# A change to a kernel

A Trainium2 kernel in raw Bass. Each change is traced through the code before it is run; then its result is given, and at the end why.

## The inputs

The reference program's inputs, by name, type and shape:

~~~text
x: float32 [2, 1024, 256]
ctx_768: float32 [2, 64, 192]
L0_xattn_Wq: float32 [256, 256]
L0_xattn_bq: float32 [256]
L0_xattn_Wk: float32 [192, 256]
L0_xattn_bk: float32 [256]
L0_xattn_Wv: float32 [192, 256]
L0_xattn_bv: float32 [256]
L0_xattn_W1: float32 [256, 512]
L0_xattn_b1: float32 [512]
L0_xattn_W2: float32 [512, 256]
L0_xattn_b2: float32 [256]
L0_ffn_wi: float32 [1024, 256]
L0_ffn_bi: float32 [1024]
L0_ffn_wo: float32 [256, 1024]
L0_ffn_bo: float32 [256]
L0_ffn_lora_A: float32 [8, 16, 256]
L0_ffn_lora_B: float32 [8, 1024, 16]
L0_ffn_gate_w: float32 [8, 256]
L0_ffn_gate_b: float32 [8]
L1_xattn_Wq: float32 [256, 256]
L1_xattn_bq: float32 [256]
L1_xattn_Wk: float32 [192, 256]
L1_xattn_bk: float32 [256]
L1_xattn_Wv: float32 [192, 256]
L1_xattn_bv: float32 [256]
L1_ffn_weight: float32 [256, 256]
L1_ffn_disha: float32 [64, 256]
~~~

## The kernel

This version passes the check below. Parts that the changes do not touch are left out, as marked.

~~~python
import numpy as np
import concourse.bass as bass
import concourse.mybir as mybir
F32 = mybir.dt.float32
F32R = mybir.dt.float32r
U32 = mybir.dt.uint32
ALU = mybir.AluOpType
ACT = mybir.ActivationFunctionType
AX = mybir.AxisListType
P = 128
BATCH, SEQ, D = 2, 1024, 256
KEYS, DC = 64, 192
HEADS = 16
HD = D // HEADS
F1 = 512
DFF, EXPERTS, RANK = 1024, 8, 16
T = 256
NT = T // P
NBLK = BATCH * SEQ // T
TURNED = 3
BPB = SEQ // T
KC = D // P
PAIRS = HEADS // 2
PW = 2 * HD
GPC = P // PW
MXW = 2 * HEADS
CK = DC // 2
NF1 = F1 // P
NFF = DFF // P
# ... lines 30 to 33 left out
DPAIRS = PAIRS // 2
NDF = NFF // 2
NDH = NF1 // 2
# ... lines 37 to 39 left out
WIDTHS = {"wq": KC * D, "ga": KC * GA, "w1": KC * F1, "w2": NF1 * D, "lb": DFF, "wi": KC * DFF, "wo": NFF * D}
# ... lines 41 to 43 left out
SY = KEYS + D
SCORE, LINEAR = (0, D), (KEYS, 0)
FIRST = [("ident", P), ("cols", 20), ("kmask", 8), ("pmask", 2), ("order", HEADS)]
# ... lines 47 to 51 left out
BQ, B1, BI, BK0, BK1, BQ1 = 0, 2, 6, 14, 16, 18
def build(nc, io):
    sb = lambda name, shape, dt=F32: nc.alloc_sbuf_tensor(name, [shape[0], int(np.prod(shape[1:]))], dt)
# ... lines 55 to 74 left out
    XTC = pair("xtc", KC, KC * T)
# ... lines 76 to 89 left out
    wh, wl, raw = {}, {}, {}
    for n, width in WIDTHS.items():
        wh[n] = sb(n + "_h", [P, width], F32R)
        at = here()
        wl[n] = sb(n + "_l", [P, width], F32R)
# ... lines 95 to 97 left out
    def views(t, parts):
        out, at = {}, 0
# ... lines 100 to 105 left out
    ident, cols, kmask, pmask, order = (views(first, FIRST)[n] for n, _ in FIRST)
    lanes, b2row, gbrow, eid = (views(kept, KEPT)[n] for n, _ in KEPT)
    nbi = sb("nbi", [P, NFF])
    crow = sb("crow", [P, D])
# ... lines 110 to 115 left out
    v0 = sb("v0", [P, BATCH * D])
# ... lines 117 to 124 left out
    late = sb("late", [P, 2 * D])
    avg = sb("avg", [P, 2])
# ... lines 127 to 132 left out
    wqm = sb("wqm", [P, D])
# ... lines 134 to 137 left out
    XTA = pair("xta", KC, KC * T)
    XT, Q32 = r3(xn1, KC), r3(qs, KC)
    SCALES = scales[:, :].rearrange("p (n t) -> p t n", t=NT)
    QU = pair("qu", KC, KC * T)
    OA = pair("oa", KC, KC * T)
# ... lines 143 to 149 left out
    mx = sb("mx", [P, NT * MXW])
    MX = r3(mx, NT)[:, :, 0:HEADS]
    ex = sb("ex", [P, PAIRS * T])
# ... lines 153 to 161 left out
    gsum, grec, gnum, gate = (sb(n, [P, NT]) for n in ("gsum", "grec", "gnum", "gate"))
# ... lines 163 to 173 left out
    kv0 = temp("kv0", [CK, 2 * D + 2 * BATCH * 2 * KEYS])
    kv1 = temp("kv1", [CK, 2 * 2 * D])
# ... lines 176 to 183 left out
    kt1 = temp("kt1", [P, KC * P])
    CTX, CTXD, WK1, WV1 = 2 * D, 2 * D, 0, 2 * D
# ... lines 186 to 188 left out
    psT, psI, psS, psP = (nc.alloc_psum_tensor(n, [P, 1024], F32) for n in ("psT", "psI", "psS", "psP"))
    T_, I_, S_, P_ = (lambda k, t=t: t[:, 512 * k:512 * k + 512] for t in (psT, psI, psS, psP))
    FIRST_BANKS = (S_(0), S_(1), T_(0), T_(1))
    BANKS = (I_(0), I_(1), S_(0), S_(1))
    TURN, SCORES, ETS = (T_(0), S_(0)), (T_(1), S_(1)), (ET, ET_END)
    as32 = lambda ap: ap.bitcast(F32)
    x_v = io["x"].rearrange("(b p t) d -> b p t d", p=P, t=NT)
    out_v = io["out"].rearrange("(b p t) d -> b p t d", p=P, t=NT)
    S = sem
    block = nc.Block()
    with block:
        @block.sync
        def _(sp):
# ... lines 202 to 226 left out
            def stack_q(b, r, groups=range(GPC)):
                half = (0, 1, 0)[r]
# ... lines 229 to 232 left out
            def keys_out(hl, b):
                sp.wait_ge(S("kd_h" if hl == 0 else "kd_l"), KC)
                at = slice(b * KC * P, (b + 1) * KC * P)
# ... lines 236 to 279 left out
        def _(pe):
            mm = nc.tensor.matmul
# ... lines 282 to 289 left out
            def passes(parts, chunks, pairs, start, stop):
                for a, b in pairs:
                    for i, (out, lhs, rhs) in enumerate(parts):
                        for k, c in enumerate(chunks):
                            last = mm(out, lhs(a, c), rhs(b, c), start=start and (a, b) == pairs[0] and i == 0 and k == 0,
                                      stop=stop and k == len(chunks) - 1, skip_group_check=True)
                return last
            def w(name, m, n=P):
                return lambda a, c: (WH, WL)[a][name][:, c, m:m + n]
            def x_of(halves, lo=0, n=T):
                return lambda a, c: halves[a][:, c, lo:lo + n]
            def transposes(j, b, bank):
                for t in range(NT):
                    pe.wait_ge(S(f"ln{j}_xh"), b * NT + t + 1)
                    for c in range(KC):
                        last = nc.tensor.transpose(bank[:, c * T + t * P:c * T + (t + 1) * P],
                                                   XN[j][:, t, c * P:(c + 1) * P], ident)
                last.then_inc(S(f"ln{j}_T"), 1)
            def split_in(j, b):
                pe.wait_ge(S(f"ln{j}_l"), b + 1)
            def a_queries(b, bank=P_(0)):
                if b == 0:
                    pe.wait_ge(S("lo_w"), 1)
                elif b == 1:
                    pe.wait_ge(S("mx"), NT)
                else:
                    pe.wait_ge(S("o32"), (b - 1) * KC + 1)
                if b == TURNED:
                    pe.wait_ge(S("centred"), 6)
                parts = [(bank[:, m * T:(m + 1) * T], w("wq", m * P), x_of(XTA)) for m in range(KC)]
                pe.wait_ge(S("ln1_h"), b + 1)
                passes(parts, range(KC), ((0, 0), (1, 0)), True, False)
                pe.wait_ge(S("ln1_l"), b + 1)
                passes(parts, range(KC), ((0, 1),), False, True).then_inc(S("q_ps"), 1)
            def a_row_scores(b, t, bank=S_):
                if t == 0:
                    pe.wait_ge(S("qh"), (b + 1) * KC)
                    if b == 0:
# ... lines 328 to 339 stand in the diff
                    last = mm(bank(m), QU[0][:, m, t * P:(t + 1) * P], KB[:, b // BPB * KC + m, :], start=True, stop=True)
                last.then_inc(S("row_sc"), 1)
            def row_scores(b):
                pe.wait_ge(S("qh"), (b + 1) * KC)
# ... lines 344 to 350 stand in the diff
                            rows, at = slice(PW * g, PW * g + PW), t * T + m * P
                            last = mm(FIRST_BANKS[g][:, at:at + P], QU[0][rows, m, t * P:(t + 1) * P],
                                      KB[rows, b // BPB * KC + m, g * P:(g + 1) * P], start=True, stop=True)
                last.then_inc(S("row_sc"), NT)
            def a_max_transposes(b):
                pe.wait_ge(S("mx"), (b + 1) * NT)
                pe.wait_ge(S("x1"), b)
                nc.tensor.transpose(P_(1)[0:NT * MXW, 0:P], mx[:, :], ident).then_inc(S("mxT_ps"), 1)
            def first_max_transposes():
                pe.wait_ge(S("mx"), NT)
                pe.wait_ge(S("consts"), 2)
                for t in range(NT):
                    for g in range(GPC):
                        last = mm(P_(1)[PW * g:PW * g + PW, t * P:(t + 1) * P], mx[:, t * MXW:(t + 1) * MXW], ident,
                                  start=True, stop=True)
                last.then_inc(S("mxT_ps"), 1)
            def first_scores(pairs):
                for x, y in pairs:
# ... lines 369 to 374 stand in the diff
                            pe.wait_ge(S("ql"), m + 1)
                        for g in range(GPC):
                            rows = slice(PW * g, PW * g + PW)
                            mm(FIRST_BANKS[g][:, m * T:(m + 1) * T], (kd_h, kd_l)[x][rows, m * P:(m + 1) * P],
                               QU[y][rows, m, :], start=m == 0 and (x, y) == (0, 0), stop=False, skip_group_check=True)
            def first_scores_less_maxima():
                pe.wait_ge(S("tables"), BATCH + 1)
                pe.wait_ge(S("mstack"), NT)
                for m in range(KC):
                    for g in range(GPC):
                        rows = slice(PW * g, PW * g + PW)
                        last = mm(FIRST_BANKS[g][:, m * T:(m + 1) * T], heads[rows, m * P:(m + 1) * P],
# ... lines 387 to 394 stand in the diff
                        pe.wait_ge(S("tables"), b // BPB + 1)
                    for r in range(3):
                        pe.wait_ge(S(f"qstack{r}"), b * 16 * GPC)
                    pe.wait_ge(S("mstack"), (b + 1) * NT)
                if d >= 2:
                    pe.wait_ge(S("ex"), b * DPAIRS + d - 1)
                for k in range(2):
                    last = mm(S_(d % 2)[:, k * T:(k + 1) * T], KS[:, b // BPB * PAIRS + 2 * d + k, :],
                              QS[:, 2 * d + k, :], start=True, stop=True)
                last.then_inc(S("sc"), 1)
# ... lines 405 to 414 left out
            def a_attend(b):
                if b == BPB:
                    pe.wait_ge(S("v0_ready"), 3)
                at = b // BPB * D
                for c in range(PAIRS):
                    if c % 2 == 0:
                        pe.wait_ge(S("ex"), b * DPAIRS + c // 2 + 1)
                    m, g = c // GPC, c % GPC
                    for odd in range(2):
                        keys = slice(odd * KEYS, (odd + 1) * KEYS)
# ... lines 425 to 434 stand in the diff
                if u == 0:
                    pe.wait_ge(S("ol"), (b + 1) * KC)
                passes(parts, range(KC), ((0, 1),), False, True).then_inc(S("hs_ps"), 1)
            def a_out(b, half):
                if b == 0 and half == 0:
                    pe.wait_ge(S("lo_wp"), 1)
                parts = [(P_(1)[:, t * D:(t + 1) * D], x_of(HS, t * P, P), w("w2", 0, D)) for t in range(NT)]
                pe.wait_ge(S("hsh"), b * NDH + half + 1)
                passes(parts, range(2 * half, 2 * half + 2), ((0, 0), (0, 1)), half == 0, False)
                if half == 0:
                    return
                pe.wait_ge(S("hsl"), (b + 1) * NDH)
# ... lines 447 to 453 stand in the diff
                pe.wait_ge(S("ln2_h"), b + 1)
                passes(parts, range(KC), ((0, 0), (0, 1)), True, False)
                pe.wait_ge(S("ln2_l"), b + 1)
                passes(parts, range(KC), ((1, 0),), False, True).then_inc(S("ga_ps"), 1)
            def f_lora_transposes(b):
                pe.wait_ge(S("am"), b + 1)
                for k in range(2 * NT):
                    last = nc.tensor.transpose(P_(0)[:, k * P:(k + 1) * P], am[:, k * P:(k + 1) * P], ident)
                last.then_inc(S("amT"), 1)
            def f_base(b, u, bank=None):
# ... lines 464 to 469 left out
                if bank is None:
                    bank = I_(u % 2)
# ... lines 472 to 476 left out
            def f_lora(b, u, which, signal, bank=None):
                bank = I_(u % 2) if bank is None else bank
                for k in range(2):
                    f = 2 * u + k
                    for q, (x, y) in enumerate(((0, 0), (1, 0), (0, 1))):
                        last = mm(bank[:, k * T:(k + 1) * T], (WH, WL)[x]["lb"][:, 0, f * P:(f + 1) * P],
                                  AT[y][:, which, :], start=False, stop=q == 2, skip_group_check=True)
                last.then_inc(S(signal), 1)
# ... lines 485 to 491 stand in the diff
                pe.wait_ge(S("r1"), b * NDF + u + 1)
                f_lora(b, u, 1, "second_ps", bank)
# ... lines 494 to 500 stand in the diff
                    passes(part, range(NFF), ((0, 0), (0, 1)), t == 0, False)
                if low:
                    pe.wait_ge(S("hidl"), (b + 1) * NDF)
                    last = passes(part, range(NFF), ((1, 0),), False, True)
# ... lines 505 to 523 left out
            def c_transpose(b):
                pe.wait_ge(S("y"), (b + 1) * NT)
                pe.wait_ge(S("ex1"), b + 1)
                nc.tensor.transpose(T_(1)[:, 0:P], sc1[:, :], ident).then_inc(S("ex1T"), 1)
            def c_attend(b):
# ... lines 529 to 531 left out
                at = b // BPB * 2
                for t in range(NT):
                    rows = slice(t * KEYS, (t + 1) * KEYS)
                    for q, (x, y_) in enumerate(((0, 0), (1, 0), (0, 1))):
# ... lines 536 to 542 stand in the diff
                        last = nc.tensor.transpose(T_(0)[:, (b * KC + c) * P:(b * KC + c + 1) * P],
                                                   v1[:, b * D + c * P:b * D + (c + 1) * P], ident)
# ... lines 545 to 550 stand in the diff
                              stop=c == KC - 1)
                last.then_inc(S("gw_mean"), 1)
            def fold_values():
                pe.wait_ge(S("v1t"), 1)
                pe.wait_ge(S("gw"), 1)
                for b in range(BATCH):
                    for c in range(KC):
# ... lines 558 to 570 stand in the diff
                    for k in range(2):
                        last = mm(I_(0)[:, m * P:(m + 1) * P], a1[:, k * D + m * P:k * D + (m + 1) * P],
                                  a1[:, CTX + k * P:CTX + (k + 1) * P], start=k == 0, stop=k == 1)
                last.then_inc(S("kt0_ps"), 1)
            def values(out, w_at, b):
                for k in range(2):
                    o = CTXD + k * 2 * P + b * P
                    last = mm(out, kv0[:, o:o + P], w_at[:, k * D:(k + 1) * D], start=k == 0, stop=k == 1)
# ... lines 579 to 592 stand in the diff
                for m in range(KC):
                    for k in range(2):
# ... lines 595 to 606 stand in the diff
                for m in range(KC):
# ... lines 608 to 613 stand in the diff
                last.then_inc(S("g_ps"), 1)
# ... lines 615 to 619 left out
            def last_f_out(b):
                def high(t, u):
                    pe.wait_ge(S("hidh"), b * NDF + u + 1)
                    for c in range(2):
                        for f in (2 * u, 2 * u + 1):
                            mm(P_(t)[:, 0:D], HH[:, f, t * P:(t + 1) * P], (WH, WL)[c]["wo"][:, f, :],
                               start=c == 0 and f == 0, stop=False, skip_group_check=True)
                def low(t, chunks=range(NFF)):
                    for f in chunks:
                        if f % 2 == 0:
                            pe.wait_ge(S("hidl"), b * NDF + f // 2 + 1)
                        last = mm(P_(t)[:, 0:D], HL[:, f, t * P:(t + 1) * P], WH["wo"][:, f, :], start=False,
                                  stop=f == NFF - 1, skip_group_check=True)
                    if f == NFF - 1:
                        last.then_inc(S("x2_ps"), 1)
# ... lines 635 to 648 left out
            def filler(bank, count):
                for _ in range(count):
                    mm(bank[:, 0:T], zeros[:, 0:P], zeros[:, :], start=True, stop=True)
# ... lines 652 to 668 left out
            def end(b):
                for t in range(NT):
                    parts = [(SCORES[t][:, 0:SY], x_of(XTC, t * P, P), folded_weights(b))]
# ... lines 672 to 674 left out
                    passes(parts, range(KC), ((1, 0),), False, True).then_inc(S("sc1_ps"), 1)
# ... lines 676 to 678 left out
                at = b // BPB * 2
                for t in range(NT):
                    pe.wait_ge(S("el"), b + t + 1)
                    for q, (x, y_) in enumerate(((0, 0), (1, 0), (0, 1))):
                        last = mm(P_(t), ETS[t][x][0:KEYS, 0, :], VV[y_][0:KEYS, at:at + 2, :], start=q == 0, stop=q == 2)
# ... lines 684 to 701 stand in the diff
                    if A_:
                        a_scores(a, 3)
                    f_second(f, 0)
                    if A_:
# ... lines 706 to 762 left out
                elif F_:
                    c_turn(f)
            def opening():
# ... lines 766 to 816 stand in the diff
            drain(NBLK - 1, NBLK - 2)
            end(NBLK - 1)
        @block.scalar
        def _(act):
            A = nc.scalar.activation
            def first_maxima():
                act.wait_ge(S("mxT_ps"), 1)
                A(mxs[:, :], P_(1)[:, 0:T], ACT.Identity).then_inc(S("mstack"), NT)
            def first_exps(m):
                act.wait_ge(S("sc"), DPAIRS)
# ... lines 827 to 835 left out
            def high(j, b, dst, bank):
                act.wait_ge(S(f"ln{j}_T"), b + 1)
                A(dst[0], bank.rearrange("p (c n) -> p c n", c=KC), ACT.Identity).then_inc(S(f"ln{j}_h"), 1)
            def across_high(b):
                act.wait_ge(S("xt_in"), (b - TURNED + 1) * 16)
                act.wait_ge(S("q_ps"), b)
                A(XTA[0], XT, ACT.Identity).then_inc(S("ln1_h"), 1)
            def centred_high():
                act.wait_ge(S("q_ps"), TURNED)
                act.wait_ge(S("centred"), 4)
                A(wh["wq"][:, :], qs[:, :], ACT.Identity).then_inc(S("centred"), 1)
            def queries(b):
# ... lines 848 to 854 stand in the diff
                    A(QU[0][:, m, :], src, ACT.Identity, bias=cols[:, BQ + m:BQ + m + 1]).then_inc(S("qh"), 1)
            def maxima(b):
                act.wait_ge(S("mxT_ps"), b + 1)
                for t in range(NT):
                    A(QS[3 * PW:SROWS, :, t * P:(t + 1) * P],
                      P_(1)[t * MXW:t * MXW + HEADS, 0:P].unsqueeze(1).broadcast_to([HEADS, PAIRS, P]),
                      ACT.Identity).then_inc(S("mstack"), 1)
            def exps(b, d):
                act.wait_ge(S("sc"), b * DPAIRS + d + 1)
                A(EX[:, 2 * d:2 * d + 2, :], S_(d % 2).rearrange("p (k n) -> p k n", k=2), ACT.Exp,
                  scale=SCALE).then_inc(S("ex"), 1)
# ... lines 866 to 884 left out
            def lora_high(b):
                act.wait_ge(S("amT"), b + 1)
                A(AT[0], P_(0).rearrange("p (c n) -> p c n", c=2), ACT.Identity).then_inc(S("ath"), 1)
            def first_relu(b, u, bank=None):
                bank = I_(u % 2) if bank is None else bank
# ... lines 890 to 919 left out
            def high_weights(n, k=0, parts=1):
                act.wait_ge(S("ld_" + n), 16)
                at = slice(k * WIDTHS[n] // parts, (k + 1) * WIDTHS[n] // parts)
                A(wh[n][:, at], raw[n][:, at], ACT.Identity).then_inc(S("hi_w"), 1)
# ... lines 924 to 938 left out
            def end(b):
# ... lines 940 to 948 left out
                at = LINEAR[b // BPB]
# ... lines 950 to 960 left out
                A(XN[2][:, 0, :], P_(0)[:, D:2 * D], ACT.Identity, scale=rec1[:, 0:1]).then_inc(S("zs"), 1)
                act.wait_ge(S("x4"), b + 1)
# ... lines 963 to 974 stand in the diff
                    act.wait_ge(S("v1"), 1)
                    A(VV[0][:, 0:2 * BATCH:2, :], r3(v1, BATCH), ACT.Identity).then_inc(S("vv_h"), 1)
                if F_:
# ... lines 978 to 1041 left out
            def opening():
                high_weights("wq")
                act.wait_ge(S("kt0_ps"), 1)
                act.wait_ge(S("ld_first"), 16)
                for m in range(KC):
                    A(kt0_h[:, m * P:(m + 1) * P], I_(0)[:, m * P:(m + 1) * P], ACT.Identity,
                      bias=cols[:, BK0 + m:BK0 + m + 1]).then_inc(S("kt0_h"), 1)
                normalise(1, 0, x_of_block(0))
                high(1, 0, XTA, T_(1))
# ... lines 1051 to 1063 stand in the diff
                hidden_high(0, 0)
                hidden(0, 1)
                hidden_high(0, 1)
# ... lines 1067 to 1076 stand in the diff
                      I_(0)[:, 0:KC * P].rearrange("p (c b k) -> p c b k", c=KC, b=BATCH)[:, :, b, :],
                      ACT.Identity).then_inc(S("g_in"), 1)
# ... lines 1079 to 1085 stand in the diff
            drain(NBLK - 1, NBLK - 2)
            end(NBLK - 1)
        @block.vector
        def _(dve):
# ... lines 1090 to 1094 left out
            def statistics(j, b, src):
                for t in range(NT):
                    V.bn_stats(r3(lnst[j][0], NT)[:, t, :], src[:, t, :]).then_inc(S(f"ln{j}_st"), 1)
# ... lines 1098 to 1107 left out
            def low(j, b, dst, bank):
                dve.wait_ge(S(f"ln{j}_h"), b + 1)
                V.tensor_tensor(dst[1], bank.rearrange("p (c n) -> p c n", c=KC), as32(dst[0]), SUB).then_inc(
                    S(f"ln{j}_l"), 1)
            def queries_scaled(b):
# ... lines 1113 to 1115 left out
                for m in range(KC):
                    V.tensor_tensor(Q32[:, m, :].rearrange("p (t n) -> p t n", t=NT),
                                    P_(0)[:, m * T:(m + 1) * T].rearrange("p (t n) -> p t n", t=NT), SCALES,
                                    MULT).then_inc(S("q32"), 1)
            def centred_low():
                dve.wait_ge(S("centred"), 5)
                V.tensor_tensor(wl["wq"][:, :], qs[:, :], as32(wh["wq"][:, :]), SUB).then_inc(S("centred"), 1)
            def queries_low(b):
# ... lines 1124 to 1131 stand in the diff
                dve.wait_ge(S("row_sc"), b * NT + t + 1)
                if b == 0:
                    V.reduce_max(MX[:, t, :], ps[:, :].rearrange("p (h k) -> p h k", h=HEADS), AX.X).then_inc(S("mx"), 1)
                    return
                V.reduce_max(MX[:, t, :].rearrange("p (g m j) -> p m g j", g=GPC, m=KC),
                             ps[:, :].rearrange("p (m g j k) -> p m g j k", m=KC, g=GPC, j=2), AX.X).then_inc(S("mx"), 1)
            def heads_max(b, half, ps):
                dve.wait_ge(S("row_sc"), (b + 1) * NT)
                V.reduce_max(MX[:, :, half * 8:half * 8 + 8].rearrange("p t (g h) -> p t g h", g=2),
                             ps[:, :].rearrange("p (g t h k) -> p t g h k", g=2, t=NT, h=4), AX.X).then_inc(S("mx"), 1)
# ... lines 1142 to 1168 left out
            def first_residual(b):
# ... lines 1170 to 1173 left out
                V.tensor_tensor(xmid[:, :], P_(1), xr[:, :], ADD).then_inc(S("x1"), 1)
            def experts(b):
                lg3, srt3, idx3, idxf3 = (r3(t, NT) for t in (lg, srt, idx, idxf))
                ga3 = P_(0).rearrange("p (t n) -> p t n", t=NT)
                dve.wait_ge(S("ga_ps"), b + 1)
# ... lines 1179 to 1185 stand in the diff
                V.tensor_tensor(r3(srtd, NT), srt3, srt3[:, :, 0:1].broadcast_to([P, NT, EXPERTS]), SUB).then_inc(
                    S("srtd"), 1)
                for t in range(NT):
                    V.max_index(idx3[:, t, :], srt3[:, t, :], lg3[:, t, :]).then_inc(S("idx"), 1)
# ... lines 1190 to 1211 left out
            def hidden_sum(b, u, bank=None):
                bank = I_(u % 2) if bank is None else bank
# ... lines 1214 to 1225 left out
            def weights_shift(b):
                dve.wait_ge(S("ln3_rs"), b + 1)
                at = SCORE[b // BPB]
# ... lines 1229 to 1281 left out
            def tile_low(j, b, t, dst):
                dve.wait_ge(S(f"ln{j}_h"), b + t + 1)
                part = slice(t * P, (t + 1) * P)
                V.tensor_tensor(dst[1][:, :, part], TURN[t][:, 0:KC * P].rearrange("p (c n) -> p c n", c=KC),
                                as32(dst[0][:, :, part]), SUB).then_inc(S(f"ln{j}_l"), 1)
            def end(b):
# ... lines 1288 to 1301 left out
                at = SCORE[b // BPB]
# ... lines 1303 to 1335 left out
            def body(a, f, c, h):
                A_, F_, C_, H_ = (v is not None for v in (a, f, c, h))
# ... lines 1338 to 1416 left out
            def low_weights(n, k=0, parts=1):
                dve.wait_ge(S("hi_w"), HIGH_ORDER.index(f"wi{k}" if n == "wi" else n) + 1)
                at = slice(k * WIDTHS[n] // parts, (k + 1) * WIDTHS[n] // parts)
                V.tensor_tensor(wl[n][:, at], raw[n][:, at], as32(wh[n][:, at]), SUB).then_inc(S("lo_w"), 1)
            def diagonal(kd, kt, signal):
                for m in range(KC):
                    V.tensor_tensor(
                        kd[:, :].rearrange("p (b m h k) -> p b m h k", b=BATCH, m=KC, h=2)[:, :, m],
# ... lines 1425 to 1434 stand in the diff
                    dve.wait_ge(S("v0_ready"), 1)
                    V.tensor_tensor(v0z[:, :], v0[:, at], vmask, MULT).then_inc(S("v0_ready"), 1)
            def attended_low(b, m):
                dve.wait_ge(S("oh"), b * KC + m + 1)
                V.tensor_tensor(OA[1][:, m, :], O32[:, m, :], as32(OA[0][:, m, :]), SUB).then_inc(S("ol"), 1)
            def hidden_low(b, u):
                dve.wait_ge(S("hsh"), b * NDH + u + 1)
                two = slice(2 * u, 2 * u + 2)
                V.tensor_tensor(HS[1][:, two, :], HS32[:, two, :], as32(HS[0][:, two, :]), SUB).then_inc(S("hsl"), 1)
            def keys_of_second():
                dve.wait_ge(S("kt1_ps"), 1)
                V.tensor_tensor(r3(kt1, KC), T_(0)[:, 0:KC * P].rearrange("p (m n) -> p m n", m=KC),
# ... lines 1447 to 1459 stand in the diff
            V.memset(mx[:, :], 0.0).then_inc(S("consts"), 1)
            V.memset(zeros[:, :], 0.0).then_inc(S("consts"), 1)
            V.memset(mhalf[:, :], -0.5).then_inc(S("consts"), 1)
            def opening():
                dve.wait_ge(S("x_in"), 16)
                norm_stats(1, 0, x_of_block(0))
                low_weights("wq")
                dve.wait_ge(S("kt0_h"), KC)
                for m in range(KC):
                    V.scalar_tensor_tensor(out=kt0_l[:, m * P:(m + 1) * P], in0=I_(0)[:, m * P:(m + 1) * P],
# ... lines 1470 to 1487 stand in the diff
                norm_stats(1, 1, x_of_block(1))
# ... lines 1489 to 1511 stand in the diff
                dve.wait_ge(S("nbi"), 1)
            opening()
# ... lines 1514 to 1518 left out
        def _(pool):
# ... lines 1520 to 1532 left out
                G_.tensor_tensor(OA[1][:, m, :], O32[:, m, :], as32(OA[0][:, m, :]), ALU.subtract).then_inc(S("ol"), 1)
# ... lines 1534 to 1562 left out
                G_.tensor_tensor(qs[:, :], as32(wh["wq"][:, :]), as32(wl["wq"][:, :]), ALU.add).then_inc(S("centred"), 1)
# ... lines 1564 to 1591 left out
                inverse(4, 1)
            def body(a, f, c, h):
# ... lines 1594 to 1599 stand in the diff
                    gated(f)
                    sum_low(f, 0)
# ... lines 1602 to 1627 left out
            def low_weights(n, k, parts):
                pool.wait_ge(S("hi_w"), HIGH_ORDER.index(f"wi{k}" if n == "wi" else n) + 1)
                at = slice(k * WIDTHS[n] // parts, (k + 1) * WIDTHS[n] // parts)
                G_.tensor_tensor(wl[n][:, at], raw[n][:, at], as32(wh[n][:, at]), ALU.subtract).then_inc(S("lo_wp"), 1)
# ... lines 1632 to 1643 left out
            def opening():
# ... lines 1645 to 1650 left out
                pool.wait_ge(S("ld_vrows"), 16)
# ... lines 1652 to 1657 left out
                pool.wait_ge(S("kt0_h"), KC)
# ... lines 1659 to 1664 stand in the diff
                pool.wait_ge(S("ld_wc"), 16)
# ... lines 1666 to 1672 stand in the diff
            drain(NBLK - 1, NBLK - 2)
            end(NBLK - 1)
IN = ["x", "xt", "a1", "first", "kept", "wq", "kv0", "vrows", "kv1", "passing", "w1", "w2", "ga", "lb", "late", "wi", "wo",
# ... lines 1676 to 1740 left out
~~~

## The check

Each version is built for the chip and then run in the instruction-level simulator with its race detector on. The run must end, and the outputs must be finite and agree with the reference within bounds. A version can fail by a data race, a semaphore race, a deadlock, NaN or inf, wrong values, a read of memory that it has not written, or a refusal by the build. The simulator fills memory that was never written with NaN and refuses most reads of bytes that still belong to an earlier tile. The race detector takes semaphore waits and drains, with what follows from them, as order. Queue order serves between TensorE's matmuls and transposes, except in the row-tile case below; on another engine it does not order a compute instruction's write after an earlier compute instruction's read, whatever the distance. It also counts as data races, when nothing orders them, two engines on one PSUM bank and 32-partition quadrant, reads included; two matmuls from different row tiles of one tiling mode into one bank and quadrant; and two Pool instructions in which different Q7 cores both read or both write the same 16 partitions, the cores being counted from each operand's start partition. A wait on an engine's compute instruction covers its earlier compute instructions. Most reads of SBUF or PSUM bytes last written under another tensor's name are refused, padding included.

## Change 1, to the kernel above

~~~diff
--- before.py
+++ after.py
@@ -328,12 +328,8 @@
                         pe.wait_ge(S("kb0"), 1)
                     if b == BPB:
                         pe.wait_ge(S("tables"), 4)
-                    if b == 1:
-                        pe.wait_ge(S("ex"), DPAIRS)
                     if b > 1:
                         pe.wait_ge(S("hs"), b * NDH)
-                elif b == 1:
-                    pe.wait_ge(S("hs"), NDH)
                 elif b > 1:
                     pe.wait_ge(S("mx"), b * NT + t)
                 for m in range(KC):
@@ -344,7 +340,11 @@
                 if b == BPB:
                     pe.wait_ge(S("tables"), 4)
                 pe.wait_ge(S("hs"), b * NDH)
-                pe.wait_ge(S("z"), (b - 2) * NT)
+                if b == 1:
+                    pe.wait_ge(S("kt1"), 1)
+                    pe.wait_ge(S("v0"), BATCH)
+                if b > 2:
+                    pe.wait_ge(S("z"), (b - 2) * NT)
                 for t in range(NT):
                     for m in range(KC):
                         for g in range(GPC):
@@ -369,6 +369,7 @@
                     for m in range(KC):
                         if (x, y) == (0, 0):
                             pe.wait_ge(S("mx"), 1)
+                            pe.wait_ge(S("centred"), 2)
                         elif x:
                             pe.wait_ge(S("kd_l"), KC)
                         else:
@@ -387,8 +388,6 @@
                                   mxs[rows, :], start=False, stop=True, skip_group_check=True)
                 last.then_inc(S("sc"), DPAIRS)
             def a_scores(b, d):
-                if b == 1 and d == 1:
-                    pe.wait_ge(S("crow"), 2)
                 if d == 0:
                     if b == 1 or b == BPB:
                         pe.wait_ge(S(f"ks{b // BPB}"), 16 * 3)
@@ -425,10 +424,23 @@
                         last = mm(P_(odd)[PW * g:PW * g + PW, m * T:(m + 1) * T], v0[keys, at + c * PW:at + (c + 1) * PW],
                                   EX[keys, c, :], start=True, stop=True)
                 last.then_inc(S("pv"), 1)
+            def first_hidden():
+                pe.wait_ge(S("lo_w"), 2)
+                parts = [[(S_(u)[:, k * T:(k + 1) * T], w("w1", (2 * u + k) * P), x_of(OA)) for k in range(2)]
+                         for u in range(NDH)]
+                for m in range(KC):
+                    pe.wait_ge(S("oh"), m + 1)
+                    for u in range(NDH):
+                        passes(parts[u], [m], ((0, 0), (1, 0)), m == 0, False)
+                    pe.wait_ge(S("ol"), m + 1)
+                    for u in range(NDH):
+                        last = passes(parts[u], [m], ((0, 1),), False, m == KC - 1)
+                        if m == KC - 1:
+                            last.then_inc(S("hs_ps"), 1)
+                    if m == 0:
+                        values1(0)
             def a_hidden(b, u):
                 if u == 0:
-                    if b == 0:
-                        pe.wait_ge(S("lo_w"), 2)
                     pe.wait_ge(S("oh"), (b + 1) * KC)
                 parts = [(S_(u)[:, k * T:(k + 1) * T], w("w1", (2 * u + k) * P), x_of(OA)) for k in range(2)]
                 passes(parts, range(KC), ((0, 0), (1, 0)), True, False)
@@ -447,7 +459,7 @@
                 passes(parts, range(NF1), ((1, 0),), False, True).then_inc(S("x1_ps"), 1)
             def f_gate(b, h):
                 if b == 0:
-                    pe.wait_ge(S("lo_w"), 4)
+                    pe.wait_ge(S("lo_wp"), 3)
                 if h is not None:
                     pe.wait_ge(S("ql"), (h + 1) * KC)
                 parts = [(P_(0)[:, t * 256:t * 256 + GA], x_of(XTF, t * P, P), w("ga", 0, GA)) for t in range(NT)]
@@ -485,7 +497,7 @@
             def f_first(b, u, bank=None):
                 if u == 0:
                     if b == 0:
-                        pe.wait_ge(S("lo_wp"), 3)
+                        pe.wait_ge(S("lo_wp"), 4)
                     pe.wait_ge(S("atl"), b + 1)
                 f_lora(b, u, 0, "first_ps", bank)
             def f_second(b, u, bank=None):
@@ -494,7 +506,7 @@
             def f_out(b, t, high=True, low=True):
                 if t == 0:
                     if b == 0:
-                        pe.wait_ge(S("lo_wp"), 5)
+                        pe.wait_ge(S("lo_wp"), 6)
                     pe.wait_ge(S("hidh"), (b + 1) * NDF)
                 part = [(I_(0)[:, t * D:(t + 1) * D], x_of((HH, HL), t * P, P), w("wo", 0, D))]
                 if high:
@@ -536,7 +548,7 @@
                         last = mm(T_(t), ET[x][rows, 0, :], VV[y_][rows, at:at + 2, :], start=q == 0, stop=q == 2)
                 last.then_inc(S("p1"), 1)
             def fold_turn():
-                pe.wait_ge(S("g_in"), BATCH)
+                pe.wait_ge(S("crow"), 2)
                 pe.wait_ge(S("v1"), 1)
                 for b in range(BATCH):
                     for c in range(KC):
@@ -545,6 +557,7 @@
                 last.then_inc(S("v1t_ps"), 1)
             def fold_means():
                 pe.wait_ge(S("consts"), 1)
+                pe.wait_ge(S("g_in"), BATCH)
                 pe.wait_ge(S("wc_sum"), 1)
                 for c in range(KC):
                     last = mm(T_(1)[:, 0:GW], avg[:, 0:1].broadcast_to([P, P]), GWR[:, c, :], start=c == 0,
@@ -558,13 +571,14 @@
                         last = mm(T_(0)[:, b * D:(b + 1) * D], v1t[:, (b * KC + c) * P:(b * KC + c + 1) * P],
                                   GWR[:, c, KEYS:KEYS + D], start=c == 0, stop=c == KC - 1)
                 last.then_inc(S("vw_ps"), 1)
-            def query_means():
-                pe.wait_ge(S("consts"), 1)
-                parts = [as32(t["wq"][:, c * D:(c + 1) * D]) for t in (wh, wl) for c in range(KC)]
-                for n, part in enumerate(parts):
-                    last = mm(S_(1)[:, 0:D], avg[:, 0:1].broadcast_to([P, P]), part, start=n == 0,
-                              stop=n == len(parts) - 1)
-                last.then_inc(S("centred"), 1)
+            def query_means(half):
+                pe.wait_ge(S("lo_w"), 1)
+                for c in range(KC):
+                    part = as32((wh, wl)[half]["wq"][:, c * D:(c + 1) * D])
+                    last = mm(T_(0)[:, 0:D], avg[:, 0:1].broadcast_to([P, P]), part, start=half == 0 and c == 0,
+                              stop=half == 1 and c == KC - 1)
+                if half == 1:
+                    last.then_inc(S("centred"), 1)
             def keys0():
                 pe.wait_ge(S("ld_a1"), 16)
                 for m in range(KC):
@@ -579,14 +593,16 @@
                 return last
             def constant_parts():
                 pe.wait_ge(S("ld_wo"), 16)
+                pe.wait_ge(S("ql"), 2 * KC)
                 for f in range(NFF):
                     g = f % GPC
-                    last = mm(S_(1)[PW * g:PW * g + PW, 0:D], cols[:, BI + f:BI + f + 1].broadcast_to([P, PW]),
+                    last = mm(P_(0)[PW * g:PW * g + PW, 0:D], cols[:, BI + f:BI + f + 1].broadcast_to([P, PW]),
                               raw["wo"][:, f * D:(f + 1) * D], start=f < GPC, stop=f >= GPC)
                 last.then_inc(S("crow_ps"), 1)
             def constant_row():
                 pe.wait_ge(S("crow"), 1)
-                mm(S_(1)[:, 0:D], avg[:, 1:2].broadcast_to([P, P]), y[:, 0:D], start=True, stop=True).then_inc(
+                pe.wait_ge(S("mx"), 2 * NT - 1)
+                mm(T_(0)[:, 0:D], avg[:, 1:2].broadcast_to([P, P]), y[:, 0:D], start=True, stop=True).then_inc(
                     S("crow_ps"), 1)
             def keys1():
                 pe.wait_ge(S("ld_kv1"), 16)
@@ -595,12 +611,9 @@
                         last = mm(T_(0)[:, m * P:(m + 1) * P], kv1[:, WK1 + k * D + m * P:WK1 + k * D + (m + 1) * P],
                                   a1[:, CTX + k * P:CTX + (k + 1) * P], start=k == 0, stop=k == 1)
                 last.then_inc(S("kt1_ps"), 1)
-            def values1():
+            def values1(b):
                 pe.wait_ge(S("ld_kv1"), 16)
-                pe.wait_ge(S("ql"), 2 * KC)
-                for b in range(BATCH):
-                    last = values(I_(1)[:, b * D:(b + 1) * D], kv1[:, WV1:WV1 + 2 * D], b)
-                last.then_inc(S("v1_ps"), 1)
+                values(I_(1)[:, b * D:(b + 1) * D], kv1[:, WV1:WV1 + 2 * D], b).then_inc(S("v1_ps"), 1)
             def folded_keys():
                 pe.wait_ge(S("kt1"), 1)
                 pe.wait_ge(S("ld_passing"), 16)
@@ -608,6 +621,7 @@
                     for k in range(KC):
                         last = mm(I_(0)[:, m * P:(m + 1) * P], wq1t[:, k * D + m * P:k * D + (m + 1) * P],
                                   kt1[:, k * P:(k + 1) * P], start=k == 0, stop=k == 1)
+            def folded_biases():
                 for k in range(KC):
                     last = mm(I_(0)[:, 256:256 + P], cols[:, BQ1 + k:BQ1 + k + 1].broadcast_to([P, P]),
                               kt1[:, k * P:(k + 1) * P], start=k == 0, stop=k == 1)
@@ -684,18 +698,20 @@
                     last.then_inc(S("p1"), 1)
             def body(a, f, c, h):
                 A_, F_, C_, H_ = (v is not None for v in (a, f, c, h))
-                if A_:
-                    a_scores(a, 0)
-                    a_scores(a, 1)
-                if F_:
+                if f == 0:
                     f_lora_transposes(f)
-                if f == 0:
-                    fold_means()
+                    fold_turn()
+                a_scores(a, 0)
+                a_scores(a, 1)
+                if f > 0:
+                    f_lora_transposes(f)
                 if C_:
                     c_scores(c, 0)
                     c_scores(c, 1)
                 if F_:
                     f_first(f, 0)
+                    if f == 0:
+                        fold_means()
                     if A_:
                         a_scores(a, 2)
                     f_first(f, 1)
@@ -766,51 +782,46 @@
                 pe.wait_ge(S("consts"), 3)
                 filler(P_(1), 4)
                 keys0()
+                pe.wait_ge(S("ld_first"), 16)
+                filler(P_(1), 2)
+                transposes(1, 0, T_(1))
                 pe.wait_ge(S("ld_kv0"), 16)
                 values(S_(0)[:, 0:D], kv0, 0).then_inc(S("v0_ps"), 1)
-                pe.wait_ge(S("ld_first"), 16)
-                transposes(1, 0, T_(1))
-                filler(P_(1), 2)
                 a_queries(0)
-                filler(P_(1), 1)
+                query_means(0)
                 pe.wait_ge(S("v0"), 1)
                 a_row_scores(0, 0)
                 pe.wait_ge(S("kt0_l"), KC)
                 a_row_scores(0, 1, I_)
+                query_means(1)
                 first_scores(((0, 0), (1, 0)))
                 first_max_transposes()
                 first_scores(((0, 1),))
                 first_scores_less_maxima()
+                filler(I_(1), 1)
                 first_attend(0)
                 first_attend(1)
-                query_means()
+                values(T_(1)[:, 0:D], kv0, 1).then_inc(S("v0_ps"), 1)
                 transposes(1, 1, I_(0))
-                values(T_(1)[:, 0:D], kv0, 1).then_inc(S("v0_ps"), 1)
                 keys1()
-                a_hidden(0, 0)
-                pe.wait_ge(S("centred"), 2)
-                a_hidden(0, 1)
-                a_queries(1, I_(1))
+                first_hidden()
+                a_queries(1)
                 a_out(0, 0)
                 a_out(0, 1)
-                pe.wait_ge(S("kt1"), 1)
-                pe.wait_ge(S("v0"), BATCH)
-                a_row_scores(1, 0, T_)
-                a_row_scores(1, 1, S_)
-                values1()
+                row_scores(1)
+                constant_parts()
+                values1(1)
                 folded_keys()
                 pe.wait_ge(S("mx"), 2 * NT - 1)
                 transposes(2, 0, T_(1))
-                pe.wait_ge(S("mx"), 2 * NT)
-                constant_parts()
+                folded_biases()
                 a_max_transposes(1)
+                constant_row()
                 f_gate(0, 1)
                 pe.wait_ge(S("gb"), 1)
                 f_base(0, 0)
-                constant_row()
                 pe.wait_ge(S("v1"), 1)
                 f_base(0, 1)
-                fold_turn()
             opening()
             for i in range(1, NBLK):
                 body(i, i - 1, i - 2 if i >= 2 else None, i + 1 if i + 1 < NBLK else None)
@@ -848,7 +859,7 @@
                 for m in range(KC):
                     if b < TURNED:
                         act.wait_ge(S("q_ps"), b + 1)
-                        src = (I_(1) if b == 1 else P_(0))[:, m * T:(m + 1) * T]
+                        src = P_(0)[:, m * T:(m + 1) * T]
                     else:
                         act.wait_ge(S("q32"), (b - TURNED) * KC + m + 1)
                         src = Q32[:, m, :]
@@ -963,12 +974,12 @@
                 act.dma_start(out_v[b][:, 0, :], X4[:, 0, :]).then_inc(S("stored"), 16)
             def body(a, f, c, h):
                 A_, F_, C_, H_ = (v is not None for v in (a, f, c, h))
-                if A_:
-                    exps(a, 0)
-                if F_:
+                if f == 0:
                     lora_high(f)
-                if A_:
-                    exps(a, 1)
+                exps(a, 0)
+                if f > 0:
+                    lora_high(f)
+                exps(a, 1)
                 if f == 0:
                     act.wait_ge(S("v1t_ps"), 1)
                     A(v1t[:, :], T_(0), ACT.Identity).then_inc(S("v1t"), 1)
@@ -1051,13 +1062,15 @@
                 high_weights("w1")
                 queries(0)
                 high_weights("w2")
+                act.wait_ge(S("centred"), 1)
+                A(wqm[:, :], T_(0)[:, 0:D], ACT.Identity).then_inc(S("centred"), 1)
                 first_maxima()
                 first_exps(0)
                 first_exps(1)
                 normalise(1, 1, x_of_block(1))
                 attended(0, 0)
+                high(1, 1, XTA, I_(0))
                 high_weights("wi", 0, 2)
-                high(1, 1, XTA, I_(0))
                 attended(0, 1)
                 high_weights("wi", 1, 2)
                 hidden(0, 0)
@@ -1067,10 +1080,11 @@
                 queries(1)
                 high_weights("ga")
                 high_weights("lb")
+                high_weights("wo")
+                act.wait_ge(S("crow_ps"), 1)
+                A(y[:, 0:D], P_(0)[:, 0:D], ACT.Identity).then_inc(S("crow"), 1)
                 normalise(2, 0, XMID)
                 high(2, 0, XTF, T_(1))
-                act.wait_ge(S("crow_ps"), 1)
-                A(y[:, 0:D], S_(1)[:, 0:D], ACT.Identity).then_inc(S("crow"), 1)
                 act.wait_ge(S("g_ps"), 1)
                 for b in range(BATCH):
                     A(GWR[:, :, b * (KEYS + D):b * (KEYS + D) + KEYS],
@@ -1079,7 +1093,6 @@
                 A(gb[:, :], I_(0)[:, 256:256 + P], ACT.Identity).then_inc(S("gb"), 1)
                 maxima(1)
                 sorted_exps(0)
-                high_weights("wo")
             opening()
             for i in range(1, NBLK):
                 body(i, i - 1, i - 2 if i >= 2 else None, i + 1 if i + 1 < NBLK else None)
@@ -1124,8 +1137,7 @@
                 dve.wait_ge(S("qh"), (b + 1) * KC)
                 for m in range(KC):
                     V.scalar_tensor_tensor(out=QU[1][:, m, :],
-                                           in0=((I_(1) if b == 1 else P_(0))[:, m * T:(m + 1) * T] if b < TURNED
-                                                else Q32[:, m, :]),
+                                           in0=P_(0)[:, m * T:(m + 1) * T] if b < TURNED else Q32[:, m, :],
                                            scalar=cols[:, BQ + m:BQ + m + 1], in1=as32(QU[0][:, m, :]),
                                            op0=ADD, op1=SUB).then_inc(S("ql"), 1)
             def row_max(b, t, ps=psS):
@@ -1179,7 +1191,6 @@
                 V.tensor_tensor(lg3, ga3[:, :, EXPERTS * RANK:GA], gbrow.unsqueeze(1).broadcast_to([P, NT, EXPERTS]),
                                 ADD).then_inc(S("lg"), 1)
                 dve.wait_ge(S("lg"), b + 1)
-                V.tensor_copy(gnum[:, :], lg3[:, :, 0])
                 for t in range(NT):
                     V.max(srt3[:, t, :], lg3[:, t, :]).then_inc(S("srt"), 1)
                 dve.wait_ge(S("srt"), (b + 1) * NT)
@@ -1425,10 +1436,13 @@
                         as32(kt[:, m * P:(m + 1) * P]).rearrange("p (b k) -> p b k", b=BATCH).unsqueeze(2).broadcast_to(
                             [P, BATCH, 2, KEYS]),
                         pmask.unsqueeze(1).unsqueeze(3).broadcast_to([P, BATCH, 2, KEYS]), MULT).then_inc(S(signal), 1)
-            def first_values(b, bank):
+            def masked_values(b, bank):
+                dve.wait_ge(S("ld_vrows"), 16)
                 dve.wait_ge(S("v0_ps"), b + 1)
                 at = slice(b * D, (b + 1) * D)
                 V.tensor_tensor(v0[:, at], bank[:, 0:D], vmask, MULT).then_inc(S("v0"), 1)
+            def first_values(b):
+                at = slice(b * D, (b + 1) * D)
                 dve.wait_ge(S("v0"), b + 1)
                 V.tensor_tensor(v0[:, at], v0[:, at], bvrow0, ADD).then_inc(S("v0_ready"), 1)
                 if b == 0:
@@ -1447,13 +1461,13 @@
                                 cols[:, BK1:BK1 + KC].unsqueeze(2).broadcast_to([P, KC, P]), ADD).then_inc(S("kt1"), 1)
             def values_of_second():
                 dve.wait_ge(S("ld_passing"), 16)
-                dve.wait_ge(S("v1_ps"), 1)
+                dve.wait_ge(S("v1_ps"), BATCH)
                 V.tensor_tensor(r3(v1, BATCH), I_(1).rearrange("p (b n) -> p b n", b=BATCH),
                                 bvrow1.unsqueeze(1).broadcast_to([P, BATCH, D]), ADD).then_inc(S("v1"), 1)
             def constant():
                 dve.wait_ge(S("ld_late"), 16)
                 dve.wait_ge(S("crow_ps"), 2)
-                V.scalar_tensor_tensor(out=crow[:, :], in0=late[:, 0:D], scalar=2.0, in1=S_(1)[:, 0:D],
+                V.scalar_tensor_tensor(out=crow[:, :], in0=late[:, 0:D], scalar=2.0, in1=T_(0)[:, 0:D],
                                        op0=MULT, op1=ADD).then_inc(S("crow"), 1)
             V.memset(avg[:, 0:1], 1.0 / D)
             V.memset(avg[:, 1:2], 1.0 / PW).then_inc(S("consts"), 1)
@@ -1470,18 +1484,18 @@
                                            scalar=cols[:, BK0 + m:BK0 + m + 1], in1=as32(kt0_h[:, m * P:(m + 1) * P]),
                                            op0=ADD, op1=SUB).then_inc(S("kt0_l"), 1)
                 diagonal(kd_h, kt0_h, "kd_h")
+                low(1, 0, XTA, T_(1))
                 V.tensor_tensor(r3(kb, BATCH * KC)[:, 0:KC, :].rearrange("p m (h k) -> p m h k", h=8),
                                 as32(kt0_h[:, :]).rearrange("p (m b k) -> p m b k", m=KC, b=BATCH)[:, :, 0].unsqueeze(
                                     2).broadcast_to([P, KC, 8, KEYS]),
                                 kmask.unsqueeze(1).unsqueeze(3).broadcast_to([P, KC, 8, KEYS]), MULT).then_inc(S("kb0"), 1)
-                low(1, 0, XTA, T_(1))
+                masked_values(0, S_(0))
                 dve.wait_ge(S("kt0_l"), KC)
                 diagonal(kd_l, kt0_l, "kd_l")
-                dve.wait_ge(S("ld_vrows"), 16)
-                first_values(0, S_(0)[:, 0:D])
                 row_max(0, 0)
                 row_max(0, 1, psI)
                 queries_low(0)
+                first_values(0)
                 low_weights("w1")
                 dve.wait_ge(S("x_in"), 32)
                 dve.wait_ge(S("ln1_xh"), NT)
@@ -1489,23 +1503,21 @@
                 V.tensor_scalar(nbi[:, :], cols[:, BI:BI + NFF], -1.0, None, MULT).then_inc(S("nbi"), 1)
                 first_attended(0)
                 first_attended(1)
-                dve.wait_ge(S("centred"), 1)
-                V.tensor_copy(wqm[:, :], S_(1)[:, 0:D]).then_inc(S("centred"), 1)
                 attended_low(0, 1)
                 low(1, 1, XTA, I_(0))
-                first_values(1, T_(1)[:, 0:D])
+                low_weights("wi", 1, 2)
+                masked_values(1, T_(1))
+                first_values(1)
                 keys_of_second()
-                low_weights("wi", 1, 2)
                 hidden_low(0, 1)
                 queries_low(1)
-                low_weights("ga")
                 first_residual(0)
                 dve.wait_ge(S("x1"), 1)
                 norm_stats(2, 0, XMID)
-                row_max(1, 0, psT)
-                row_max(1, 1)
+                heads_max(1, 1, psT)
+                heads_max(1, 0, psS)
+                values_of_second()
                 low(2, 0, XTF, T_(1))
-                values_of_second()
                 experts(0)
                 constant()
                 gates(0)
@@ -1594,6 +1606,8 @@
                 A_, F_, C_, H_ = (v is not None for v in (a, f, c, h))
                 if H_:
                     scale(1, h)
+                if f == 0:
+                    low_weights("wo", 0, 2)
                 if F_:
                     if f == 0:
                         pool.wait_ge(S("crow"), 2)
@@ -1659,6 +1673,7 @@
                 second_row_keys()
                 hidden_low(0, 0)
                 low_weights("wi", 0, 2)
+                low_weights("ga", 0, 1)
                 scale(2, 0)
                 residual(1)
                 low_weights("lb", 0, 1)
@@ -1666,7 +1681,6 @@
                 pool.wait_ge(S("ld_late"), 16)
                 G_.tensor_tensor(GWR[:, :, KEYS:KEYS + D], GWR[:, :, KEYS:KEYS + D],
                                  late[:, D:2 * D].unsqueeze(1).broadcast_to([P, KC, D]), ALU.add).then_inc(S("wc_sum"), 1)
-                low_weights("wo", 0, 2)
             opening()
             for i in range(1, NBLK):
                 body(i, i - 1, i - 2 if i >= 2 else None, i + 1 if i + 1 < NBLK else None)
~~~

### Trace

1. Hunks in order.
- `a_row_scores`: b==1 waits go.
- `row_scores`: for b==1 adds `kt1` and `v0` waits; four `FIRST_BANKS`.
- `first_scores`: adds `centred` 2.
- `a_scores`: loses `crow` 2.
- New `first_hidden`: S_(0), S_(1), semaphores `oh`, `ol`, `hs_ps`; calls `values1(0)` into I_(1).
- `f_gate`, `f_first`, `f_out`: `lo_wp` 3, 4, 6.
- `fold_turn`, `fold_means`: `g_in` and `crow` waits move.
- `query_means(half)`: T_(0), was S_(1).
- `constant_parts` to P_(0), `constant_row` to T_(0).
- `values1(b)`: `v1_ps` counts 2. `folded_biases` is split off.
- PE `body` and `opening` are reordered; `a_queries(1)` uses P_(0).
- ACT: `queries` source, `body` order, the `wqm` copy, `high(1,1)`, `wo`, `crow`.
- DVE: `queries_low`, `gnum` copy removed, `masked_values`/`first_values`, `constant`, opening order with `heads_max`.
- Pool: `ga` low part added, `wo` half 0 moved to `body`.

2. Weight counters. ACT's order stays wq, w1, w2, wi0, wi1, ga, lb, wo, so the `hi_w` indices do not move. The Pool total for `f_out` was 5 and one `ga` step is added: w2 1, wi0 2, ga 3, lb 4, wo halves 5 and 6. The gates 3, 4 and 6 match. DVE's `lo_w` loses only ga, after wq 1, w1 2, wi1 3. This closes.

3. `query_means` in T_(0). Half 0 starts the bank. Between the halves PE writes S_(0), S_(1), I_(0) and I_(1), so no other `start` clears T_(0). Half 1 ends with `last.then_inc(S("centred"), 1)`. ACT waits for 1, copies to `wqm`, and makes it 2. Can `first_scores` overwrite T_(0) early? It runs `pe.wait_ge(S("centred"), 2)` first. ACT reaches that copy after `queries(0)` and w2, and needs nothing from `first_scores`, so no cycle. The later values 4, 5 and 6 keep their chain.

4. First values. `values(S_(0)...,0)` raises `v0_ps` to 1. `masked_values(0, S_(0))` waits for `ld_vrows` and `v0_ps` 1, and raises `v0` to 1. PE then writes row scores in S_(0) after `v0` 1. `first_values(0)` waits `v0` 1 and raises `v0_ready` to 1, then to 2; `first_values(1)` raises it to 3, as `a_attend(4)` needs. DVE's `low(1,0)` sits before `masked_values(0)` and needs ACT's `high`, hence `transposes(1,0)`, which PE issues before `values`. No loop there.

5. `row_scores(1)`. It waits for `qh` 4, `hs` 2, `kt1` 1, `v0` 2. S_(0), S_(1) were read by ACT's hidden pieces (`hs`). T_(0) held `keys1` (`kt1`). T_(1) held the second values (`v0` 2). Each 32-row g has its own bank, so different row tiles do not share a bank. DVE reads psT as half 1 (g=2,3) and psS as half 0, matching the order S_(0), S_(1), T_(0), T_(1). Columns are t*256+m*128, which is `(g t h k)` with h=4, k=64. This is sound.

6. `first_hidden`, PSUM side. For m=0 the first matmul into S_(0) has `start=True` and clears that bank. Column half k=1 then finds clear bits and overwrites. The same holds for S_(1). For m=1 all have `start=False` and add. The PSUM page of the Trainium skill gives this per-bank clearing, so interleaving two different banks is legal.

7. `first_hidden`, operand side. For m=0 PE runs `pe.wait_ge(S("ol"), m + 1)`, that is `ol` ≥ 1, then reads `OA[1][:, 0, :]` by the pair (0,1). The old `a_hidden` waited `ol` ≥ (b+1)*KC = 2 before touching either chunk. Who makes the first increment?

DVE's opening has `attended_low(0, 1)` only, writing `OA[1][:, 1, :]` after `dve.wait_ge(S("oh"), b * KC + m + 1)`, that is `oh` ≥ 2. No printed DVE opening line calls it for m=0. Pool has the same subtraction, `G_.tensor_tensor(OA[1][:, m, :], ... ).then_inc(S("ol"), 1)`. The Pool opening lines that would call it are left out, but a total of 2 for block 0 needs one more increment, and chunk 0 is the one remaining. Hence chunk 0 is Pool's and chunk 1 is DVE's, on one semaphore.

8. Is DVE's increment ordered after Pool's? DVE's waits `oh` 2 from ACT. ACT's printed opening runs `attended(0, 0)`, `high(1, 1, XTA, I_(0))`, wi0, `attended(0, 1)`. The printed waits there are `ln1_T` and a load, none on `ol`; the inside of ACT's `attended` is left out. Those ACT steps give Pool time but are not an order. With Pool late, `oh` reaches 2, DVE makes `ol` 1, and PE passes the wait for m=0 while `OA[1][:, 0, :]` is still being written. So `ol` ≥ 1 can be met by either of two increments from different engines. For m=1 the value 2 needs both and is sound.

9. Could another wait cover chunk 0? After `oh` 1 PE only issues the (0,0) and (1,0) passes. The earlier `lo_w` 2 is DVE's counter and `ld_kv1` comes later. Queue order on PE says nothing of Pool. The suspicion stands.

10. Remaining PSUM. `values1(0)` writes I_(1)[0:256]; `values1(1)` writes the other half, and its start clears bits, not data. `a_queries(1)` uses P_(0) after `ol` 2, hence after the attend outputs were read. `constant_parts` takes P_(0) after `ql` 4, and ACT reads it before `crow` 1, which `constant_row` waits for ahead of `f_gate`. `constant_row` in T_(0) waits for `mx` 3, DVE's psT reduction; DVE reads the result before `crow` 2, and `fold_turn` waits for that. `folded_keys` uses I_(0), whose last reader `low(1,1)` precedes `v0` 2 on DVE.

11. Progress. DVE's `values_of_second` needs `v1_ps` 2, issued before `transposes(2,0)`. `constant` sits behind `experts(0)`, whose `ga_ps` comes after `constant_row`, which waits only for `crow` 1 and `mx` 3. No cycle is seen. The removed `gnum` copy has its other writer in lines left out, so it is not judged.

12. Weighing. The one fault is the partial wait `ol` ≥ 1 on a semaphore raised by Pool for chunk 0 and DVE for chunk 1. It is a matter of order, present whichever increment lands first in the simulated timing. The consequent access conflict on `OA[1][:, 0, :]` follows from the same wait, but the ambiguous wait is met first. The forecast is a semaphore race; the remaining doubt is the unseen Pool call and the inside of ACT's `attended`.

Verdict before the run: it fails with a semaphore race (chance of passing: 9 in 100).

### Result

The version failed with a semaphore race.

~~~text
SemaphoreRace: DVE (I-3841) increments semaphore 158:ol from 1 to 2 and is not ordered after PE (I-417)'s wait for it >= 1, which can be met by Pool (I-4978) (incremented it to 1) and also by this update: on hardware the wait may pass after either.
~~~

## Trying a fix

Steps 7 and 8 found it: Pool (I-4978) raises `ol` to 1, DVE (I-3841) to 2, and PE (I-417) waits for 1. A repair must order DVE's increment after Pool's; waiting in DVE's opening keeps the split of `first_hidden`.

~~~diff
--- before.py
+++ after.py
@@ -1504,4 +1504,5 @@
                 first_attended(0)
                 first_attended(1)
+                dve.wait_ge(S("ol"), 1)
                 attended_low(0, 1)
                 low(1, 1, XTA, I_(0))
~~~

DVE's update now follows the Pool increment that PE's wait counts, so 1 means chunk 0 and 2 means both. No total changes. The new risk is a cycle if Pool needed later DVE work first, but in the failed run Pool reached 1 before DVE's update. What remains is a second fault in the reordered opening, such as the earlier `wo` conversion or a left-out wait. Chance of passing: 77 in 100.

The patched version failed with a data race.

~~~text
RaceCondition: Single-core race (core 0)
WRITE(at_h) without proper synchronization with prior op READ(kd_h_69) that updates kd_out0 to 16, but this WRITE only waited on kd_out0 >= 0. The prior op is SDMA packets on HWDGE queue of SP (qSPDynamicHW) engines 0,1,2,3,4,5,6,7,8,9,10,11,12,13,14,15 (#14 on engine 0).
Prior Instruction I-91 :  SP DMACopy wait:S[kd_h]>=2 out=[dt.float32@dr_kdh0_set:[[256, 128], [1, 256]]] in=[dt.float32@kd_h_69_set:[[512, 128], [1, 256]]] queue=qSPDynamicHW mode=Copy oob_is_err=True cce_op=AluOpType.bypass single_packet=False ant_dge_precooked=True  update:S[kd_out0]+=16
Current Instruction I-3186 : ACT Activation wait:S[amT]>=1 out=[dt.float32r@at_h_set:[[512, 128], [1, 512]]] in=[dt.float32@psP_set:[[1024, 128], [1, 512]], 0, 1, 0] func=ActivationFunctionType.Identity  update:S[ath]++1
~~~

### A second try, on top of the first

The first fault is gone; another that it hid now shows. ACT (I-3186) writes `at_h` on memory it shares with `kd_h_69`, after waiting only `amT` 1. SP's copy (I-91) out of `kd_h` reads there and raises `kd_out0`; ACT has nothing on that. Before the change `exps(1, 0)` came first: its `sc` 5 comes from `a_scores(1, 0)`, which waits for `ks0` 48 and `qstack` 64, and SP's key loads likely follow `kd_out0`. Change 1 put `lora_high(f)` ahead for f == 0, and PE's transposes ahead of those waits. A repair must put the `sc` wait before the write. A wait for `kd_out0` 16 alone may miss the second batch's half, since `at_h` spans all 512 columns. So only ACT's moved line goes back; PE's order stays.

~~~diff
--- before.py
+++ after.py
@@ -975,9 +975,6 @@
             def body(a, f, c, h):
                 A_, F_, C_, H_ = (v is not None for v in (a, f, c, h))
-                if f == 0:
-                    lora_high(f)
                 exps(a, 0)
-                if f > 0:
-                    lora_high(f)
+                lora_high(f)
                 exps(a, 1)
                 if f == 0:
~~~

`exps(1, 0)` again takes `sc` 5 before `at_h` is written, with the `ks0` and `qstack` waits behind it, as in the passing kernel. PE reaches `a_scores(1, 0)` without `ath`: the transposes need `am`, `fold_turn` needs `crow` 2 and `v1`, all from before ACT's body, so no cycle is seen. The low part likely waits for `ath`. What remains is another fault later in the run, perhaps in `fold_turn` or the moved `wo` parts. Chance of passing: 80 in 100.

The patched version passed the check.

The run confirms that both faults are gone for the check; the patched version was not run on a chip. It cures the `at_h` fault with more order than needed: `lora_high(0)` again waits for the first scores too, so the change's early place for it on ACT is given up. Waits for both batches' `kd` copies before `lora_high(f)` might serve instead, so the second try's "must put the `sc` wait before the write" was too strict. The first try's "must order DVE's increment after Pool's" was too strict as well: an order of DVE's increment after PE's wait would also do. That the key loads follow `kd_out0` was guessed at left-out SP lines.

## Why change 1 failed

The deciding rule comes from the first message and its repair: where a later increment could meet a wait in place of the intended one, it must be ordered after the wait or after the intended increment. Before the change `a_hidden` waited for `(b + 1) * KC`, a total that needs both engines.

A chip would be harmed if Pool were late: the Trainium skill's overview page has engines run in parallel and synchronise only through semaphores, so PE could read chunk 0 before it is written. That timing was not run.

The second fault has its own rule: where two tensors share bytes, every earlier instruction's read, through the old one, of the bytes to be written, a transfer's included, must be ordered before the write through the new one, and that order may hang on a wait that serves another purpose.

The trace in hindsight. The forecast of a semaphore race was right, and step 8 decided it: "`ol` ≥ 1 can be met by either of two increments from different engines". Step 7's inference from left-out lines, that Pool makes the other increment, was confirmed; that its chunk is 0 follows from DVE taking chunk 1.

Step 12 went too far in calling this "the one fault". With `ol` mended, the first try's run met a data race on `at_h`. Step 1 noted the new order of ACT's `body`, but no step checked what `lora_high(f)` loses by running before `exps(a, 0)`. The storage of `at_h` is set in left-out lines, so the sharing with `kd_h` could not be read from the printed code, though the lost `sc` wait could. Step 9 was wrong that `ld_kv1` comes later: `keys1()` waits for it before `first_hidden()`. That wait is for a load and does not order Pool's write, so the suspicion held. Step 11 left the other writer of `gnum` unjudged; the patched version passed with that copy still removed.

To carry over. When a wait for a semaphore's full count is split into waits for partial counts, list which engine makes each increment; each increment that a partial wait does not count and that could meet it in place of an intended one must be ordered after that wait or after the increments that it counts. When an instruction is moved ahead of a wait, also list what that wait protected, shared storage included.
